# Attention phase: ordering the Scalar and Vector engines' reads of the shared misc PSUM bank (query keep and flipped-sum keep)

A Trainium2 kernel in raw Bass, reviewed for correctness before it was run.

## The reference

~~~python
import numpy as np
import jax
import jax.numpy as jnp
def _softmax(x, axis=-1):
    return jax.nn.softmax(x, axis=axis)
def _gelu(x):
    return jax.nn.gelu(x, approximate=True)
def _silu(x):
    return jax.nn.silu(x)
def _sigmoid(x):
    return jax.nn.sigmoid(x)
def _layernorm(x, axis=-1, eps=1e-05):
    m = jnp.mean(x, axis=axis, keepdims=True)
    v = jnp.var(x, axis=axis, keepdims=True)
    return (x - m) / jnp.sqrt(v + eps)
def _scatter_add(tgt, idx, src, axis=0):
    return tgt.at[idx].add(src)
def _segment_sum(src, seg, n):
    return jax.ops.segment_sum(src, seg, n)
kernel_name = 'mk_seq_postln_d1_jaxref_r4_65d54b'
def setup_inputs(seed: int=0):
    np.random.seed(seed)
    _w = jnp.asarray
    def _L0_attn_setup():
        import jax, jax.numpy as jnp
        import numpy as np
        D_MODEL = 256
        N_HEAD = 16
        HEAD_DIM = D_MODEL // N_HEAD
        EPS = 1e-06
        B, T = (4, 256)
        def _eml(x, agg, eps=EPS):
            return jnp.log(jnp.abs(x) + eps) - jnp.log(agg + eps)
        def _split_heads(t):
            b, s, _ = t.shape
            return t.reshape(b, s, N_HEAD, HEAD_DIM).transpose(0, 2, 1, 3)
        key = jax.random.key(seed)
        k0, k1, k2, k3 = jax.random.split(key, 4)
        x = jax.random.normal(k0, (B, T, D_MODEL), dtype=jnp.float32)
        bound = 0.1 / np.sqrt(D_MODEL)
        w_qkv = jax.random.uniform(k1, (3 * D_MODEL, D_MODEL), jnp.float32, -bound, bound)
        w_ky = jax.random.uniform(k2, (D_MODEL, D_MODEL), jnp.float32, -bound, bound)
        w_proj = jax.random.uniform(k3, (D_MODEL, D_MODEL), jnp.float32, -bound, bound)
        return {'x': x, 'w_qkv': w_qkv, 'w_ky': w_ky, 'w_proj': w_proj}
    _L0_attn_in = _L0_attn_setup()
    def _L0_ffn_setup():
        import jax, jax.numpy as jnp
        import numpy as np
        D_IN, D_HID = (256, 1024)
        def _ternary(key, shape):
            return jax.random.randint(key, shape, -1, 2).astype(jnp.float32)
        def _tlin(x, w, s):
            return jnp.einsum('bsi,oi->bso', x, w) * s
        key = jax.random.key(seed)
        ks = jax.random.split(key, 12)
        inv = lambda fan: 1.0 / np.sqrt(fan).astype(np.float32)
        return {'x': jax.random.normal(ks[0], (4, 512, D_IN), dtype=jnp.float32), 'w1_w': _ternary(ks[1], (D_HID, D_IN)), 'w1_s': jax.random.uniform(ks[2], (D_HID,), dtype=jnp.float32) * inv(D_IN), 'w2_w': _ternary(ks[3], (D_HID, D_IN)), 'w2_s': jax.random.uniform(ks[4], (D_HID,), dtype=jnp.float32) * inv(D_IN), 'h1_w': _ternary(ks[5], (D_HID, D_HID)), 'h1_s': jax.random.uniform(ks[6], (D_HID,), dtype=jnp.float32) * inv(D_HID), 'h2_w': _ternary(ks[7], (D_HID, D_HID)), 'h2_s': jax.random.uniform(ks[8], (D_HID,), dtype=jnp.float32) * inv(D_HID), 'w3_w': _ternary(ks[9], (D_IN, D_HID)), 'w3_s': jax.random.uniform(ks[10], (D_IN,), dtype=jnp.float32) * inv(D_HID)}
    _L0_ffn_in = _L0_ffn_setup()
    _d = {'L0_attn_x': _L0_attn_in['x'], 'L0_attn_w_qkv': _L0_attn_in['w_qkv'], 'L0_attn_w_ky': _L0_attn_in['w_ky'], 'L0_attn_w_proj': _L0_attn_in['w_proj'], 'L0_ffn_w1_w': _L0_ffn_in['w1_w'], 'L0_ffn_w1_s': _L0_ffn_in['w1_s'], 'L0_ffn_w2_w': _L0_ffn_in['w2_w'], 'L0_ffn_w2_s': _L0_ffn_in['w2_s'], 'L0_ffn_h1_w': _L0_ffn_in['h1_w'], 'L0_ffn_h1_s': _L0_ffn_in['h1_s'], 'L0_ffn_h2_w': _L0_ffn_in['h2_w'], 'L0_ffn_h2_s': _L0_ffn_in['h2_s'], 'L0_ffn_w3_w': _L0_ffn_in['w3_w'], 'L0_ffn_w3_s': _L0_ffn_in['w3_s']}
    _x0 = _d['L0_attn_x']
    _d['L0_attn_x'] = jax.random.normal(jax.random.fold_in(jax.random.key(seed), 1), (8, 512, 256), dtype=_x0.dtype)
    del _x0
    return _d
def reference(L0_attn_x, L0_attn_w_qkv, L0_attn_w_ky, L0_attn_w_proj, L0_ffn_w1_w, L0_ffn_w1_s, L0_ffn_w2_w, L0_ffn_w2_s, L0_ffn_h1_w, L0_ffn_h1_s, L0_ffn_h2_w, L0_ffn_h2_s, L0_ffn_w3_w, L0_ffn_w3_s):
    def _L0_attn_ref(x, w_qkv, w_ky, w_proj):
        import jax, jax.numpy as jnp
        import numpy as np
        D_MODEL = 256
        N_HEAD = 16
        HEAD_DIM = D_MODEL // N_HEAD
        EPS = 1e-06
        B, T = (4, 256)
        def _eml(x, agg, eps=EPS):
            return jnp.log(jnp.abs(x) + eps) - jnp.log(agg + eps)
        def _split_heads(t):
            b, s, _ = t.shape
            return t.reshape(b, s, N_HEAD, HEAD_DIM).transpose(0, 2, 1, 3)
        b, t, _ = x.shape
        qkv = x @ w_qkv.T
        q, k, v = jnp.split(qkv, 3, axis=-1)
        q, k, v = (_split_heads(q), _split_heads(k), _split_heads(v))
        scale = 1.0 / np.sqrt(HEAD_DIM)
        L = jnp.einsum('bhqd,bhkd->bhqk', q, k) * scale
        mask = jnp.tril(jnp.ones((t, t), dtype=L.dtype))[None, None]
        k_y = _split_heads(x @ w_ky.T)
        L_y = jnp.einsum('bhqd,bhkd->bhqk', q, k_y) * scale
        agg = jnp.sum(jnp.exp(jnp.clip(L_y, -15.0, 15.0)) * mask, axis=-1, keepdims=True) + EPS
        r = _eml(L, agg)
        w = jax.nn.softplus(r) * mask
        A = w / (jnp.sum(w, axis=-1, keepdims=True) + EPS)
        out = jnp.einsum('bhqk,bhkd->bhqd', A, v)
        out = out.transpose(0, 2, 1, 3).reshape(b, t, D_MODEL)
        return out @ w_proj.T
    def _L0_ffn_ref(x, w1_w, w1_s, w2_w, w2_s, h1_w, h1_s, h2_w, h2_s, w3_w, w3_s):
        import jax, jax.numpy as jnp
        import numpy as np
        D_IN, D_HID = (256, 1024)
        def _ternary(key, shape):
            return jax.random.randint(key, shape, -1, 2).astype(jnp.float32)
        def _tlin(x, w, s):
            return jnp.einsum('bsi,oi->bso', x, w) * s
        h = jax.nn.silu(_tlin(x, w1_w, w1_s)) * _tlin(x, w2_w, w2_s)
        h = jax.nn.gelu(_tlin(h, h1_w, h1_s), approximate=False)
        h = jax.nn.gelu(_tlin(h, h2_w, h2_s), approximate=False)
        return _tlin(h, w3_w, w3_s)
    x = L0_attn_x
    x = _layernorm(x + _L0_attn_ref(x, L0_attn_w_qkv, L0_attn_w_ky, L0_attn_w_proj), axis=-1)
    x = _layernorm(x + _L0_ffn_ref(x, L0_ffn_w1_w, L0_ffn_w1_s, L0_ffn_w2_w, L0_ffn_w2_s, L0_ffn_h1_w, L0_ffn_h1_s, L0_ffn_h2_w, L0_ffn_h2_s, L0_ffn_w3_w, L0_ffn_w3_s), axis=-1)
    return x
_drawn_inputs = setup_inputs
def setup_inputs(seed=0):
    import zlib
    import numpy as np
    out = dict(_drawn_inputs(seed))
    spreads = {}
    factors = {'L0_attn_w_qkv': 8.0,
     'L0_attn_w_ky': 8.0,
     'L0_attn_w_proj': 8.0,
     'L0_ffn_w1_w': 8.0,
     'L0_ffn_w1_s': 8.0,
     'L0_ffn_w2_w': 8.0,
     'L0_ffn_w2_s': 8.0,
     'L0_ffn_h1_w': 8.0,
     'L0_ffn_h1_s': 8.0,
     'L0_ffn_h2_w': 8.0,
     'L0_ffn_h2_s': 8.0,
     'L0_ffn_w3_w': 8.0,
     'L0_ffn_w3_s': 8.0}
    for name, (base, spread) in spreads.items():
        noise = np.random.default_rng([zlib.crc32(name.encode()), seed]).standard_normal(out[name].shape)
        drawn = base * np.exp(spread * noise) if base else spread * noise
        out[name] = jnp.asarray(drawn.astype(out[name].dtype))
    for name, factor in factors.items():
        out[name] = (out[name] * factor).astype(out[name].dtype)
    return out
~~~

## The kernel before

This version failed with a data race:

~~~text
PsumBankConflict: PSUM bank conflict (core 0): Activation READ(misc_bank) and the earlier DVE READ(misc_bank) both use PSUM bank 7, partitions 0-31, and nothing orders them: the earlier instruction is DVE instruction #9 and engine Activation is only synchronized with DVE instructions through #8. Two engines may not access one 2048-byte PSUM bank within the same 32-partition quadrant at the same time, reads included and whether or not their bytes overlap (here partitions 0-127 on DVE and 0-127 on Activation): the bank is one single-ported RAM per partition and the hardware does not arbitrate. On trn2 the NEFF runs to completion and NRT reports TRAINIUM_NC_ERROR_TYPE_PSUM_COLLISION (NRT_EXEC_COMPLETED_WITH_ERR, code 1004), a colliding read can return corrupted data and a colliding Activation or DVE write is mostly dropped; measured for every pairing of a PE write, an Activation read or write and a DVE read or write in one block, clean across quadrants and across banks. Order the two with a semaphore wait, or put them on different banks. (neuron-cc's scheduler fences such pairs, in a pass concourse does not run; Tile serializes the accesses to each PSUM bank.)
[cut]
~~~

Parts that the change does not touch are left out, as marked.

~~~python
import math
from contextlib import ExitStack
import numpy as np
import concourse.bass as bass
from concourse import mybir
F32 = mybir.dt.float32
F32R = mybir.dt.float32r
I32 = mybir.dt.int32
ALU = mybir.AluOpType
ACT = mybir.ActivationFunctionType
AX = mybir.AxisListType
P = 128
BATCH, T, D = 8, 512, 256
H, HD = 16, 16
F = 1024
TI = T // P
DT = D // P
FT = F // P
HU = H // 2
PAIRS = HU // 2
UNITS = 2 * BATCH
SW = 32
QUAD = P // SW
ONE, EXP = HD, HD + 1
EPS = 1e-6
LN_EPS = 1e-5
CLIP = 15.0
FF_COLS = {}
# ... lines 29 to 32 left out
FF_TOTAL = _at
PIECE = 512
PIECES = FF_TOTAL // PIECE
STEPS = 4
LN_STEPS = 3 * TI + 1
ATT_STEPS = 4
CHUNKS = 3
BEATS = 2 * CHUNKS
LAG = BEATS + CHUNKS
CHUNK_TILES = (((0, 0),), ((0, 3), (P, 1)), ((0, 2),))
CHUNK_COLS = (512, 512, 256)
DIAGONALS = (1, 2, 1)
KEEP_FROM = (P, 0, P)
RING = 3
BANK_PAIRS = 3
FIRST_CHECK = 3
class Unit:
    def __init__(self, batch, half):
        self.batch, self.half = batch, half
        self.index = 2 * batch + half
    def shift(self, n):
        half = self.half + n
        return Unit(self.batch + half // 2, half % 2)
# ... lines 56 to 62 left out
def attention_phase(nc, a, x1, wf, differ_sum):
    with ExitStack() as ctx:
        def sb(name, shape, dt=F32):
            return ctx.enter_context(nc.sbuf_tensor(name, shape, dt))
        def sem(name):
            return ctx.enter_context(nc.semaphore(name))
        score = ctx.enter_context(nc.psum_tensor("score_banks", [P, 2 * BANK_PAIRS, T], F32))
        acc = ctx.enter_context(nc.psum_tensor("acc_bank", [P, T], F32))
        misc = ctx.enter_context(nc.psum_tensor("misc_bank", [P, T], F32))
# ... lines 72 to 112 left out
        xq_in, xv_in, xn_in = sem("xq_in"), sem("xv_in"), sem("xn_in")
        q_ready, ky_ready, k_ready, v_ready = sem("q_ready"), sem("ky_ready"), sem("k_ready"), sem("v_ready")
        q0_made, q1_made, ky_made, k_made, v_made = sem("q0_made"), sem("q1_made"), sem("ky_made"), sem("k_made"), sem("v_made")
        y_scores, w_scores = sem("y_scores"), sem("w_scores")
        exp_done, e_clipped, e_masked, e_summed = sem("exp_done"), sem("e_clipped"), sem("e_masked"), sem("e_summed")
        abs_done, ln_done, w_summed = sem("abs_done"), sem("ln_done"), sem("w_summed")
        acc_copied, acc_flipped = sem("acc_copied"), sem("acc_flipped")
        agg_kept, att_kept = sem("agg_kept"), sem("att_kept")
        cols_step = sem("cols_step")
        spread_ready, qc_made = sem("spread_ready"), sem("qc_made")
# ... lines 123 to 142 left out
        def weights_of(k, t):
            return (k.shift(-1), t - CHUNKS) if t >= CHUNKS else (k.shift(-2), t + CHUNKS)
        def y_pair(t, i):
            return (4 * t + i) % BANK_PAIRS
# ... lines 147 to 150 left out
        def landed(k, s):
            f, of = (k.index - FIRST_CHECK, s - 1) if s else (k.index - FIRST_CHECK - 1, STEPS - 1)
            return piece_in[of % 2], 32 * f + 16 * (of // 2) + 16
        def of_quad(cols, g):
            return cols.rearrange("p i (r g) -> p i r g", g=2)[:, :, :, g]
        ALL, NONE = (0, 1, 2, 3, 4, 5), ()
        def run(slot, fori):
            slot(Unit(0, 0), w=NONE, before=(False, False))
            slot(Unit(0, 1), w=(3, 4, 5), before=(True, False), x=1)
            slot(Unit(1, 0))
            slot(Unit(1, 1), x=2, divide=0, check="first")
# ... lines 162 to 164 left out
            slot(Unit(BATCH - 1, 0), out=BATCH - 3, first_in_loop=True, check="last")
            slot(Unit(BATCH - 1, 1), project=False, divide=BATCH - 2, norm=BATCH - 3)
            slot(Unit(BATCH, 0), y=False, project=False, out=BATCH - 2)
            slot(Unit(BATCH, 1), y=False, project=False, w=(0, 1, 2), before=(False, True), divide=BATCH - 1, norm=BATCH - 2)
            slot(Unit(BATCH + 1, 0), y=False, project=False, w=NONE, before=(False, False), out=BATCH - 1)
            slot(Unit(BATCH + 1, 1), y=False, project=False, w=NONE, before=(False, False), norm=BATCH - 1)
        def sums_of(t, y, w, before):
            return before if t == 0 else (y, t - 1 in w)
        def beat_before(k, t):
            return (k, t - 1) if t else (k.shift(-1), BEATS - 1)
        @block.sync
        def _(sp):
            sp.dma_start(xq[:], a["xt"][0]).then_inc(xq_in, 16)
            for n in range(3):
                sp.dma_start(w_raw[:, :, n, :], a["w4"][:, :, n, :]).then_inc(kind_in[n], 16)
            sp.dma_start(ident[:], a["ident"]).then_inc(consts_in, 16)
            sp.dma_start(w_in[:, :, 3, :], a["w4"][:, :, 3, :]).then_inc(kind_in[3], 16)
            sp.dma_start(wp[:], a["wp"]).then_inc(consts_in, 16)
            sp.dma_start(tri[:], a["tri"]).then_inc(consts_in, 16)
            sp.dma_start(count[:], a["count"]).then_inc(consts_in, 16)
            def load_piece(k, s, check):
                n = STEPS * (k.index - FIRST_CHECK) + s
                if check != "last":
                    reach_alone(sp, piece_compared, n - 1, sp_passed)
                    reach_alone(sp, wf_copied, 16 * (n - 1), sp_passed)
                    sp.dma_start(piece[s % 2][:], a["wf"][n]).then_inc(piece_in[s % 2], 16)
                if check != "first" or s > 0:
                    reach_alone(sp, *landed(k, s), sp_passed)
                    sp.dma_start(wf[n - 1], piece[(s - 1) % 2][:]).then_inc(wf_copied, 16)
            def slot(k, y=True, x=None, out=None, norm=None, check=None, **_):
                if y and k.half == 0:
                    reach_alone(sp, k_ready, k.index, sp_passed)
                    sp.dma_start(xv[:], a["xt"][k.batch]).then_inc(xv_in, 16)
                if x is not None:
                    reach_alone(sp, q_ready, 2 * x, sp_passed)
                    sp.dma_start(xq[:], a["xt"][x]).then_inc(xq_in, 16)
                if check:
                    load_piece(k, 0, check)
                if out is not None:
                    reach_alone(sp, x1_stored, 16 * out, sp_passed)
                    sp.dma_start(res[:], a["xn"][out]).then_inc(xn_in, 16)
                if check and check != "last":
                    load_piece(k, 1, check)
                if norm is not None:
                    reach_alone(sp, ln_step, LN_STEPS * (norm + 1), sp_passed)
                    sp.dma_start(x1[norm], res[:]).then_inc(x1_stored, 16)
                if check and check != "last":
                    load_piece(k, 2, check)
                    load_piece(k, 3, check)
            run(slot, sp.Fori)
            sp.wait_ge(x1_stored, 16 * BATCH)
            sp.wait_ge(wf_copied, 16 * PIECES)
        @block.gpsimd
        def _(pool):
            for t in range(2):
                nc.gpsimd.memset(v_aug[t][:, :, :, HD:SW], 0.0)
            nc.gpsimd.memset(minus_half[:], -0.5)
            nc.gpsimd.memset(sum_exp[:], 0.0).then_inc(made_once, 1)
            pool.wait_ge(made_once, 1)
            for t in range(2):
                nc.gpsimd.memset(v_aug[t][:, :, :, ONE:ONE + 1], 1.0)
            nc.gpsimd.memset(sum_exp[:, EXP:EXP + 1], 1.0).then_inc(made_once, 1)
            def mask_e(k, t):
                reach_alone(pool, e_clipped, y_beat(k, t) + 1, pool_passed)
                n = DIAGONALS[t % CHUNKS]
                tiles = e_ring[:, t % RING, :, 0:P * n].rearrange("p h (b c) -> p h b c", b=n)
                nc.gpsimd.affine_select(out=tiles, in_=tiles, compare_op=ALU.is_ge, fill=0.0, base=0,
                                        pattern=[[0, QUAD], [0, n], [1, P]], channel_multiplier=-1).then_inc(e_masked, 1)
            def base_times(b):
                reach(pool, v_sum_copied, 2 * (b + 1))
                reach(pool, base_made, 2 * (b + 1))
                reach(pool, turned, 2 * b)
                nc.gpsimd.tensor_tensor(base_v[:].rearrange("p i h d -> p (i h) d"), v_sum[:].rearrange("p i h d -> p (i h) d"),
                                        base[:].rearrange("p i h -> p (i h)").unsqueeze(2).to_broadcast([P, TI * H, HD]),
                                        ALU.mult).then_inc(base_step, 1)
                nc.gpsimd.tensor_tensor(base_sum[:], base[:], count[:].unsqueeze(2).to_broadcast([P, TI, H]),
                                        ALU.mult).then_inc(base_step, 1)
            def slot(k, y=True, divide=None, norm=None, **_):
                for t in range(BEATS):
                    if t == 0 and divide is not None:
                        base_times(divide)
                    if y:
                        mask_e(k, t)
                    if t == 0 and norm is not None:
                        norm_root(nc, pool, norm, norm_tiles)
            run(slot, pool.Fori)
        @block.scalar
        def _(act):
            nc.scalar.preload_act_table_set("natural_log_exp_and_others")
            def natural_order(n):
                act.wait_ge(kind_in[n], 16)
                for kt in range(DT):
                    for half in range(2):
                        m = slice(P * half, P * half + P)
                        nc.scalar.copy(w_in[:, kt, n, m].rearrange("p (q r d) -> p q r d", q=PAIRS, r=2),
                                       w_raw[:, kt, n, m].rearrange("p (r d q) -> p q r d", r=2, d=HD)).then_inc(kind_made, 1)
            def q_keep(u):
                reach(act, q_ready, u.index + 1)
                reach(act, y_scores, BEATS * (u.index - 1))
                reach(act, qc_made, 2 * (u.index - 1))
                nc.scalar.mul(q[0][u.half][:], misc[:], in_quad[:, 0:1]).then_inc(q0_made, 1)
            def ky_keep(u):
                reach(act, ky_ready, u.index + 1)
                reach(act, y_scores, BEATS * (u.index - 1))
                nc.scalar.copy(ky[u.half][:], misc[:]).then_inc(ky_made, 1)
            def k_keep(u):
                reach(act, k_ready, u.index + 1)
                reach(act, w_scores, BEATS * (u.index - 1))
                nc.scalar.copy(key[u.half][:], misc[:]).then_inc(k_made, 1)
            def v_keep(u):
                reach(act, v_ready, u.index + 1)
                reach(act, w_summed, BEATS * (u.index - 1))
                reach(act, v_sum_ready, u.index - 1)
                nc.scalar.copy(v_aug[u.half][:, :, :, 0:HD],
                               misc[:].rearrange("p (i h d) -> p i h d", i=TI, h=HU)).then_inc(v_made, 1)
            def exps(k, t):
                cols = CHUNK_COLS[t % CHUNKS]
                reach(act, e_summed, y_beat(k, t) - RING + 1)
                reach(act, y_scores, y_beat(k, t) + 1)
                for i in range(2):
                    nc.scalar.activation(e_ring[:, t % RING, 2 * i:2 * i + 2, 0:cols], pair_banks(y_pair(t, i), cols),
                                         ACT.Exp).then_inc(exp_done, 1)
            def logs(k, t):
                cols = CHUNK_COLS[t % CHUNKS]
                reach(act, abs_done, 2 * w_beat(k, t) + 2)
                tiles = w_ring[:, t % RING, :, 0:cols]
                nc.scalar.activation(tiles, tiles, ACT.Ln, bias=1.0).then_inc(ln_done, 1)
            def base_make(v):
                reach(act, cols_step, 4 * v.index + 4)
                if v.half == 0:
                    reach(act, base_step, 2 * v.batch)
                nc.scalar.activation(base[:, :, HU * v.half:HU * v.half + HU], c_cols[:, :, HU:2 * HU], ACT.Ln,
                                     bias=1.0, scale=EPS).then_inc(base_made, 1)
            def v_sum_keep(v):
                reach(act, v_sum_ready, v.index + 1)
                if v.half == 0:
                    reach(act, base_step, 2 * v.batch)
                nc.scalar.copy(v_sum[:, :, HU * v.half:HU * v.half + HU, :],
                               misc[:].rearrange("p (i h d) -> p i h d", i=TI, h=HU)).then_inc(v_sum_copied, 1)
            def turn_keep(b, ct):
                reach(act, turned, 2 * b + ct + 1)
                reach(act, proj_ready, 2 * b)
                nc.scalar.copy(att_t[:, ct, :], misc[:]).then_inc(turned_kept, 1)
            def copy_sums(k, g, sums):
                if sums[0]:
                    reach(act, e_summed, y_beat(k, CHUNKS * g + CHUNKS))
                if sums[1]:
                    reach(act, w_summed, w_beat(k, CHUNKS * g + CHUNKS))
                reach(act, acc_flipped, 2 * k.index + g)
                nc.scalar.copy(acc_copy[:], acc[:]).then_inc(acc_copied, 1)
            def keep_att(k, g):
                u, m = weights_of(k, CHUNKS * g)
                reach(act, acc_flipped, 2 * k.index + g + 1)
                if m == 0 and u.half == 0:
                    reach(act, att_step, ATT_STEPS * (u.batch - 1) + 2)
                sums = misc[:].rearrange("p (i r c) -> p i r c", i=TI, c=SW)
                heads = att_raw[:, :, HU * u.half:HU * u.half + HU, :].rearrange("p i (r g) c -> p i r g c", g=2)
                nc.scalar.copy(heads[:, :, :, m // CHUNKS, :], sums[:, :, :, 0:HD + 1]).then_inc(att_kept, 1)
            def piece_halve(k, s):
                n = STEPS * (k.index - FIRST_CHECK) + s - 1
                reach(act, *landed(k, s))
                reach(act, piece_compared, n)
                nc.scalar.copy(piece_hi[:], piece[(s - 1) % 2][:]).then_inc(piece_split, 1)
            def slot(k, y=True, project=True, w=ALL, before=(True, True), out=None, check=None, **_):
                for t in range(BEATS):
                    sums = sums_of(t, y, w, before)
                    if y:
                        exps(k, t)
                    if t == 0 and 3 in w:
                        v_sum_keep(k.shift(-1))
                    if t == 1 and before[1]:
                        keep_att(k.shift(-1), 1)
                    if t == 2 and 3 in w:
                        base_make(k.shift(-1))
                    if t == 4 and 0 in w:
                        keep_att(k, 0)
                    if t == 5 and y:
                        v_keep(k)
                    if sums[1]:
                        logs(*beat_before(k, t))
                    if t in (0, 1) and out is not None:
                        turn_keep(out, t)
                    if t == 3 and project:
                        ky_keep(k.shift(1))
                    if t == 4 and project:
                        q_keep(k.shift(1))
                    if t == 5 and y:
                        k_keep(k)
                    if t < STEPS and check and (check != "first" or t > 0) and (check != "last" or t == 0):
                        piece_halve(k, t)
                    if t == 0 and any(before):
                        copy_sums(k.shift(-1), 1, before)
                    if t == CHUNKS and (y or 0 in w):
                        copy_sums(k, 0, (y, 0 in w))
            natural_order(0)
            natural_order(2)
            act.wait_ge(quads_made, 3)
            q_keep(Unit(0, 0))
            ky_keep(Unit(0, 0))
            run(slot, act.Fori)
        @block.vector
        def _(dve):
            nc.vector.memset(differ_sum[:], 0.0).then_inc(differ_added, 1)
            def natural_order(n):
                dve.wait_ge(kind_in[n], 16)
                for kt in range(DT):
                    for half in range(2):
                        m = slice(P * half, P * half + P)
                        nc.vector.tensor_copy(w_in[:, kt, n, m].rearrange("p (q r d) -> p q r d", q=PAIRS, r=2),
                                              w_raw[:, kt, n, m].rearrange("p (r d q) -> p q r d", r=2, d=HD)).then_inc(kind_made, 1)
            def make_quads():
                dve.wait_ge(consts_in, 64)
                for g in range(2):
                    mine = ident[:].rearrange("p (r g d) -> p r g d", r=QUAD, g=2)[:, :, g, :]
                    nc.vector.tensor_reduce(in_quad[:, g:g + 1], mine, AX.XY, ALU.add).then_inc(quads_made, 1)
                dve.wait_ge(quads_made, 2)
                nc.vector.tensor_scalar(in_quad[:], in_quad[:], HD ** -0.5, None, ALU.mult).then_inc(quads_made, 1)
                dve.wait_ge(quads_made, 3)
            def make_keep():
                for at in range(0, T + P, P):
                    nc.vector.tensor_copy(keep[:, at:at + P], tri[:, min(at // (2 * P), 1), :]).then_inc(keep_made, 1)
                dve.wait_ge(keep_made, 5)
                nc.vector.tensor_scalar(keep[:], keep[:], 31, 31, ALU.logical_shift_left, ALU.arith_shift_right).then_inc(keep_made, 1)
                dve.wait_ge(keep_made, 6)
                nc.vector.tensor_scalar(keep[:], keep[:], 0x7FFFFFFF, None, ALU.bitwise_and).then_inc(keep_made, 1)
                dve.wait_ge(keep_made, 7)
            def q_keep(u):
                reach(dve, q_ready, u.index + 1)
                reach(dve, y_scores, BEATS * (u.index - 1))
                reach(dve, qc_made, 2 * (u.index - 1))
                nc.vector.tensor_scalar(q[1][u.half][:], misc[:], in_quad[:, 1:2], None, ALU.mult).then_inc(q1_made, 1)
            def clip(k, t):
                cols = CHUNK_COLS[t % CHUNKS]
                reach(dve, exp_done, 2 * y_beat(k, t) + 2)
                tiles = e_ring[:, t % RING, :, 0:cols]
                nc.vector.tensor_scalar(tiles, tiles, math.exp(CLIP), math.exp(-CLIP), ALU.min, ALU.max).then_inc(e_clipped, 1)
            def absolute(k, t):
                cols = CHUNK_COLS[t % CHUNKS]
                at = KEEP_FROM[t % CHUNKS]
                reach(dve, w_summed, w_beat(k, t) - RING + 1)
                reach(dve, w_scores, w_beat(k, t) + 1)
                for i in range(2):
                    nc.vector.tensor_tensor(w_ring[:, t % RING, 2 * i:2 * i + 2, 0:cols].bitcast(I32),
                                            pair_banks(w_pair(t, i), cols).bitcast(I32),
                                            keep[:, at:at + cols].unsqueeze(1).to_broadcast([P, 2, cols]),
                                            ALU.bitwise_and).then_inc(abs_done, 1)
            def keep_agg(k, g):
                reach(dve, acc_flipped, 2 * k.index + g + 1)
                reach(dve, base_made, k.index)
                sums = misc[:].rearrange("p (i r c) -> p i r c", i=TI, c=SW)
                nc.vector.tensor_scalar(of_quad(agg_eps[:, :, HU:2 * HU], g), sums[:, :, :, EXP], EPS, EPS,
                                        ALU.add, ALU.add).then_inc(agg_kept, 1)
            def factors(v):
                start = 4 * v.index
                reach(dve, agg_kept, 2 * (v.index + 1))
                reach(dve, spread_ready, v.index)
                nc.vector.tensor_scalar(agg_eps[:, :, 0:HU], agg_eps[:, :, HU:2 * HU], EPS, None, ALU.add).then_inc(cols_step, 1)
                reach(dve, cols_step, start + 1)
                nc.vector.reciprocal(c_cols[:], agg_eps[:]).then_inc(cols_step, 1)
                reach(dve, cols_step, start + 2)
                nc.vector.tensor_copy(c_spread[:], c_cols[:, :, 0:HU].unsqueeze(3).to_broadcast([P, TI, HU, HD])).then_inc(cols_step, 2)
            def qc_make(v):
                reach(dve, spread_ready, v.index + 1)
                reach(dve, q0_made, v.index + 1)
                reach(dve, q1_made, v.index + 1)
                reach(dve, w_scores, BEATS * (v.index - 1))
                for g in range(2):
                    nc.vector.tensor_tensor(qc[g][v.half][:], misc[:], q[g][v.half][:], ALU.mult).then_inc(qc_made, 1)
            def normalise(b):
                start = ATT_STEPS * b
                reach(dve, att_kept, 4 * (b + 1))
                reach(dve, base_step, 2 * (b + 1))
                reach(dve, turned, 2 * b)
                raw = att_raw[:].rearrange("p i h c -> p (i h) c")
                sums = base_v[:].rearrange("p i h d -> p (i h) d")
                nc.vector.scalar_tensor_tensor(out=att_den[:], in0=raw[:, :, ONE], scalar=EPS,
                                               in1=base_sum[:].rearrange("p i h -> p (i h)"),
                                               op0=ALU.add, op1=ALU.add).then_inc(att_step, 1)
                nc.vector.tensor_tensor(sums, sums, raw[:, :, 0:HD], ALU.add).then_inc(att_step, 1)
                reach(dve, att_step, start + 2)
                nc.vector.reciprocal(att_inv[:], att_den[:]).then_inc(att_step, 1)
                reach(dve, att_step, start + 3)
                nc.vector.tensor_tensor(sums, sums,
                                        att_inv[:].unsqueeze(2).to_broadcast([P, TI * H, HD]), ALU.mult).then_inc(att_step, 1)
            def residual(b, half):
                reach(dve, xn_in, 16 * (b + 1))
                reach(dve, proj_ready, 2 * b + half + 1)
                two = slice(2 * half, 2 * half + 2)
                nc.vector.tensor_tensor(res[:, two, :], misc[:].rearrange("p (i d) -> p i d", i=2), res[:, two, :],
                                        ALU.add).then_inc(res_made, 1)
            def compare_piece(k, s):
                f, of = (k.index - FIRST_CHECK, s - 1) if s else (k.index - FIRST_CHECK - 1, STEPS - 1)
                reach(dve, piece_split, STEPS * f + of + 1)
                reach(dve, differ_added, f + 1)
                nc.vector.scalar_tensor_tensor(out=piece_hi[:], in0=piece[of % 2][:], scalar=1.0, in1=piece_hi[:].bitcast(F32),
                                               op0=ALU.mult, op1=ALU.not_equal,
                                               accum_out=differ[:, of:of + 1]).then_inc(piece_compared, 1)
                if of == STEPS - 1:
                    reach(dve, piece_compared, STEPS * (f + 1))
                    nc.vector.tensor_tensor(differ_sum[:], differ_sum[:], differ[:], ALU.add).then_inc(differ_added, 1)
            def slot(k, y=True, project=True, w=ALL, before=(True, True), divide=None, out=None, norm=None, check=None, **_):
                for t in range(BEATS):
                    if t == 1 and before[0]:
                        keep_agg(k.shift(-1), 1)
                        factors(k.shift(-1))
                    if t == 2 and 3 in w:
                        qc_make(k.shift(-1))
                    if t == 3 and out is not None:
                        residual(out, 1)
                    if t == 4 and y:
                        keep_agg(k, 0)
                    if t == 1 and norm is not None:
                        norm_apply(nc, dve, norm, norm_tiles)
                    if y:
                        clip(k, t)
                    if t in w:
                        absolute(k, t)
                    if t == 2 and out is not None:
                        residual(out, 0)
                    if t == 4 and project:
                        q_keep(k.shift(1))
                    if t == 4 and out is not None:
                        reach(dve, res_made, 2 * out + 2)
                        norm_statistics(nc, dve, out, norm_tiles)
                    if t == 5 and divide is not None:
                        normalise(divide)
                    if t < STEPS and check and (check != "first" or t > 0) and (check != "last" or t == 0):
                        compare_piece(k, t)
            natural_order(1)
            make_quads()
            q_keep(Unit(0, 0))
            make_keep()
            run(slot, dve.Fori)
        @block.tensor
        def _(pe):
            misc_readers = []
            def take_misc(*readers):
                for s, count in misc_readers:
                    reach(pe, s, count)
                misc_readers[:] = readers
            def project_t(u, kind, x, done):
                m = slice(P * u.half, P * u.half + P)
                for kt in range(DT):
                    mm = nc.tensor.matmul(misc[:], w_in[:, kt, kind, m], x[:, kt, :], start=kt == 0, stop=kt == DT - 1)
                mm.then_inc(done, 1)
            def q_proj(u):
                take_misc((q0_made, u.index + 1), (q1_made, u.index + 1))
                reach(pe, xq_in, 16 * (u.batch + 1))
                project_t(u, 0, xq, q_ready)
            def ky_proj(u):
                take_misc((ky_made, u.index + 1))
                reach(pe, xq_in, 16 * (u.batch + 1))
                project_t(u, 1, xq, ky_ready)
            def k_proj(u):
                take_misc((k_made, u.index + 1))
                reach(pe, xv_in, 16 * (u.batch + 1))
                project_t(u, 2, xv, k_ready)
            def v_proj(u):
                take_misc((v_made, u.index + 1))
                reach(pe, xv_in, 16 * (u.batch + 1))
                m = slice(P * u.half, P * u.half + P)
                for i in range(TI):
                    tok = slice(P * i, P * i + P)
                    for kt in range(DT):
                        mm = nc.tensor.matmul(misc[:, tok], xv[:, kt, tok], w_in[:, kt, 3, m], start=kt == 0, stop=kt == DT - 1)
                mm.then_inc(v_ready, 1)
            def scores(t, pair, left, right):
                for at, j in CHUNK_TILES[t % CHUNKS]:
                    for r in range(QUAD):
                        mm = nc.tensor.matmul(score[:, 2 * pair(t, r // 2) + r % 2, at:at + T - P * j],
                                              left[lanes(r), P * j:P * j + P], right[lanes(r), P * j:T], start=True, stop=True)
                return mm
            def scores_y(k, t):
                n, m = y_beat(k, t), w_beat(k, t)
                reach(pe, q0_made, k.index + 1)
                reach(pe, q1_made, k.index + 1)
                reach(pe, ky_made, k.index + 1)
                reach(pe, exp_done, 2 * n)
                reach(pe, abs_done, 2 * m - 1)
                scores(t, y_pair, ky[k.half], q[t // CHUNKS][k.half]).then_inc(y_scores, 1)
            def scores_w(k, t, y):
# ... lines 546 to 549 left out
                reach(pe, abs_done, 2 * m)
                reach(pe, exp_done, 2 * n + 1 if y else BEATS * UNITS * 2)
                scores(t, w_pair, key[u.half], qc[at // CHUNKS][u.half]).then_inc(w_scores, 1)
            def sum_keys(t, ring, stationary, first, last):
# ... lines 554 to 570 left out
            def flip_sums(k, g, sums):
                n = 2 * k.index + g
                readers = []
                if sums[0]:
                    readers.append((agg_kept, n + 1))
                if sums[1]:
                    readers.append((att_kept, n - 2))
                take_misc(*readers)
                reach(pe, acc_copied, n + 1)
                for i in range(TI):
                    mm = nc.tensor.transpose(misc[:, P * i:P * i + P], acc_copy[:, P * i:P * i + P], ident[:])
                mm.then_inc(acc_flipped, 1)
            def spread_c(v):
                take_misc((qc_made, 2 * v.index + 2))
# ... lines 585 to 605 left out
            def project_out(b, half):
# ... lines 607 to 614 left out
                mm.then_inc(proj_ready, 1)
            def slot(k, y=True, project=True, w=ALL, before=(True, True), out=None, first_in_loop=False, **_):
                if first_in_loop:
                    misc_readers[:] = [(k_made, k.index)]
                for t in range(BEATS):
                    sums = sums_of(t, y, w, before)
                    last = beat_before(k, t)
                    if y:
                        scores_y(k, t)
                    if t == 0 and 3 in w:
                        sum_values(k.shift(-1))
                    if t == 1 and any(before):
                        flip_sums(k.shift(-1), 1, before)
                    if t == 2 and 3 in w:
                        spread_c(k.shift(-1))
                    if t == 3 and out is not None:
                        project_out(out, 1)
# ... lines 632 to 643 left out
                    if t == 3 and project:
                        ky_proj(k.shift(1))
                    if t == 4 and project:
                        q_proj(k.shift(1))
                    if t == 5 and y:
                        k_proj(k)
# ... lines 650 to 675 left out
def feed_forward_phase(nc, a, x1, wf, differ_sum, out):
    with ExitStack() as ctx:
        def sb(name, shape, dt=F32):
            return ctx.enter_context(nc.sbuf_tensor("f_" + name, shape, dt))
        def sem(name):
            return ctx.enter_context(nc.semaphore("f_" + name))
        def bank(name):
            return ctx.enter_context(nc.psum_tensor("f_" + name, [P, 512], F32))
        RING = 4
# ... lines 685 to 710 left out
        LAYER_TILES = 4 * FT
# ... lines 712 to 791 left out
        def _(dve):
# ... lines 793 to 814 left out
            def output(c, part):
# ... lines 816 to 831 left out
                if part == 6:
                    norm_apply(nc, dve, c, norm)
            def chunk(c, before=None):
                for m in range(FT):
                    gate(c, m)
                    if m > 0:
                        lo(c, m - 1, ha_hi, ha_lo)
                    if before is not None:
                        output(before, m)
                lo(c, FT - 1, ha_hi, ha_lo)
                for layer in (1, 2):
# ... lines 843 to 858 left out
        def _(pe):
# ... lines 860 to 869 left out
            def layers(dt):
                def both(out, weight, hi, lo, first, last, weight_left=True):
                    for n, half in enumerate((hi, lo)):
                        left, right = (weight, half) if weight_left else (half, weight)
                        mm = nc.tensor.matmul(out, left.bitcast(dt), right.bitcast(dt),
                                              start=first and n == 0, stop=last and n == 1)
                    return mm
                with pe.Fori(0, BATCH) as c:
# ... lines 878 to 889 left out
                    for layer, (name, hi, lo) in enumerate((("h1", ha_hi, ha_lo), ("h2", hb_hi, hb_lo))):
                        pe.wait_ge(w_in[name], 16)
                        for m in range(FT):
                            n = FT * layer + m
                            if n < RING:
                                pe.wait_ge(gate_done, FT * c + FT - 1 + n // 2)
                            else:
                                pe.wait_ge(gelu_done, 2 * FT * c + n - RING + 1)
                            for kt in range(FT):
# ... lines 899 to 923 left out
def build(nc, a, out):
    x1 = nc.dram_tensor("x1", [BATCH, P, TI, D], F32, kind="Internal").ap()
    wf = nc.dram_tensor("wf_copy", [PIECES, P, PIECE], F32, kind="Internal").ap()
    with nc.sbuf_tensor("differ_sum", [P, STEPS], F32) as differ_sum:
        attention_phase(nc, a, x1, wf, differ_sum)
        feed_forward_phase(nc, a, x1, wf, differ_sum, out)
def kernel(L0_attn_x, L0_attn_w_qkv, L0_attn_w_ky, L0_attn_w_proj, L0_ffn_w1_w, L0_ffn_w1_s, L0_ffn_w2_w,
# ... lines 931 to 957 left out
    a = {n[3:]: nc.dram_tensor(n, v.shape, mybir.dt.from_np(v.dtype), kind="ExternalInput").ap() for n, v in arrays.items()}
    out = nc.dram_tensor("out", (BATCH, T, D), F32, kind="ExternalOutput").ap()
# ... lines 960 to 962 left out
~~~

## The change

The attention phase sends projections, flipped sums, spreads and output tiles through one PSUM bank, `misc`. Two of its contents are read by both the Scalar and the Vector engine: the query projection and the flipped accumulator sums. The change puts those reads in sequence. The Vector query keep waits for the Scalar one through `q0_made`, and the Scalar `keep_att` waits for the Vector `keep_agg` through `agg_kept` whenever that flip also carries exponential sums, and otherwise waits directly for `acc_flipped`.

~~~diff
--- before.py
+++ after.py
@@ -311,11 +311,14 @@
                 if sums[1]:
                     reach(act, w_summed, w_beat(k, CHUNKS * g + CHUNKS))
                 reach(act, acc_flipped, 2 * k.index + g)
                 nc.scalar.copy(acc_copy[:], acc[:]).then_inc(acc_copied, 1)
-            def keep_att(k, g):
+            def keep_att(k, g, aggs):
                 u, m = weights_of(k, CHUNKS * g)
-                reach(act, acc_flipped, 2 * k.index + g + 1)
+                if aggs:
+                    reach(act, agg_kept, 2 * k.index + g + 1)
+                else:
+                    reach(act, acc_flipped, 2 * k.index + g + 1)
                 if m == 0 and u.half == 0:
                     reach(act, att_step, ATT_STEPS * (u.batch - 1) + 2)
                 sums = misc[:].rearrange("p (i r c) -> p i r c", i=TI, c=SW)
                 heads = att_raw[:, :, HU * u.half:HU * u.half + HU, :].rearrange("p i (r g) c -> p i r g c", g=2)
@@ -332,13 +335,13 @@
                         exps(k, t)
                     if t == 0 and 3 in w:
                         v_sum_keep(k.shift(-1))
                     if t == 1 and before[1]:
-                        keep_att(k.shift(-1), 1)
+                        keep_att(k.shift(-1), 1, before[0])
                     if t == 2 and 3 in w:
                         base_make(k.shift(-1))
                     if t == 4 and 0 in w:
-                        keep_att(k, 0)
+                        keep_att(k, 0, y)
                     if t == 5 and y:
                         v_keep(k)
                     if sums[1]:
                         logs(*beat_before(k, t))
@@ -388,9 +391,9 @@
                 dve.wait_ge(keep_made, 6)
                 nc.vector.tensor_scalar(keep[:], keep[:], 0x7FFFFFFF, None, ALU.bitwise_and).then_inc(keep_made, 1)
                 dve.wait_ge(keep_made, 7)
             def q_keep(u):
-                reach(dve, q_ready, u.index + 1)
+                reach(dve, q0_made, u.index + 1)
                 reach(dve, y_scores, BEATS * (u.index - 1))
                 reach(dve, qc_made, 2 * (u.index - 1))
                 nc.vector.tensor_scalar(q[1][u.half][:], misc[:], in_quad[:, 1:2], None, ALU.mult).then_inc(q1_made, 1)
             def clip(k, t):
~~~

## The check

The check is the build for the chip, then a run in the instruction-level simulator with its race detector on. The run must end, and the outputs must be finite and agree with the reference within bounds. The ways it can end:

A. it passes
B. a data race: two accesses to the same memory (SBUF, PSUM or DRAM) that nothing orders, a PSUM bank conflict among them
C. a semaphore race: a wait that different increments can meet, or an increment or clear that is not ordered with a wait and can change what the wait sees
D. deadlock or hang: instructions wait on each other for ever, whether the build finds the cycle, the simulator stops, or the run times out
E. NaN or inf turns up in an output or on the way
F. wrong values: finite, but they differ from the reference by more than the check allows
G. a read of memory that was never written or still holds another tile's data, or an access out of bounds
H. the build refuses the kernel: no space, an operand or instruction that the hardware rules do not allow, or a check of the builder such as low-precision accumulation
I. the chip stops the program with an error

## The review, before the run

**The reported conflict.** DVE #9 is the first `q_keep`: one memset, four `natural_order` copies and three `make_quads` instructions precede it. It read `misc` while ACT's `nc.scalar.mul(q[0]...)` read the same bank, because both waited only on `q_ready`. DVE now has `reach(dve, q0_made, u.index + 1)`. Only ACT's mul raises `q0_made`, once per unit, so the count names exactly that read. ACT waited on `q_ready` first, so the PE write stays ordered before the DVE read, transitively.

**Other contents of `misc` with two readers.** Going by the readers shown:
- ACT alone reads ky, k, v, v_sum and turned tiles.
- DVE alone reads the spread (`qc_make`) and projection (`residual`).
- Both engines read only q and the flip. The flip is the second pair fixed.

Between different contents, `take_misc` makes PE wait for every reader before it writes again. `q_proj` lists both q0 and q1, and `flip_sums` lists agg and att. `first_in_loop` restores `(k_made, k.index)`, which matches `k_proj` as the last user of the previous slot.

**Counts for `agg_kept`.** `keep_agg(k, g)` brings it to 2k+g+1, starting with slot 0, t=4 → 1 and slot 1, t=1 → 2. `keep_att(k.shift(-1), 1, before[0])` in slot k waits for 2k, which is what `keep_agg(k-1, 1)` gives.

**Edges of the run.**
- Slot 16 has `y=False` and default `before`. Its t=1 wait is 32, met by `keep_agg(15, 1)`. Its t=4 call passes `aggs=False` and waits `acc_flipped` 33.
- Slot 17 has `before=(False, True)`. It uses `acc_flipped` 34 and 35.
- The flags match the conditions under which DVE runs `keep_agg`, so no wait is left without an increment. `att_kept` still follows n-2: n=3 gives 1 and n=34 gives 32.

**New cycles at t=1.** ACT `keep_att` now needs DVE `keep_agg`.
- `keep_agg` heads DVE's t=1. The earlier t=0 work needs `exps(k,0)`, `scores_w(k,0)` and `piece_halve(k,0)`, all ahead of ACT's t=1 keep.
- `keep_agg` also waits `base_made` k-1, raised in slot k-1 at t=2.
- `flip_sums` needs `copy_sums(k-1,1)`, at ACT's t=0.

**New cycles at t=4.**
- `keep_agg(k,0)` needs `base_made` k, raised by `base_make(k-1)` at ACT t=2 of the same slot, before `keep_att`.
- DVE `q_keep(k+1)` needs ACT `q_keep` at t=4. That follows `keep_att` (needs DVE's first t=4 instruction) and `logs(k,3)` (needs `absolute(k,3)`). Both lie ahead of DVE's `q_keep`.
- `normalise` at t=5 needs `att_kept` from t=4, again backwards in order.

**Prologue.** DVE finishes `natural_order(1)` and `make_quads` before it waits on `q0_made`. ACT needs only `quads_made` 3 and `q_ready`. There is no cycle.

**Score banks.** Uses run 4t..4t+3 modulo three pairs, 24 per slot, so the rotation continues across slots. `exp_done` 2n, `abs_done` 2m-1, `abs_done` 2m and `exp_done` 2n+1 cover the four reuses. ACT and DVE reads of a pair are therefore separated by a PE write that waited for the earlier reader. `acc` has only ACT as a reader. Score, acc and misc use 6+1+1 = 8 banks.

**Semaphore races.** `q0_made` has one incrementing engine (ACT) and `agg_kept` has one (DVE). Each wait names an exact prefix.

**Numerics.** The change touches only ordering. Splitting the softplus into `Ln(1+EPS*c)` and `Ln(1+|L|/(a+EPS))` is exact algebra. The mask zeroes entries before `Ln(·+1)`.

**Least trusted.** The earlier run stopped at the ninth DVE instruction, so everything after it is unproven in this form. That includes the hidden parts of the PE slot and the feed-forward banks. A further ACT/DVE read pair in the feed-forward gate would show as the same conflict. The visible reuse counts there (`gate_done, FT * c + FT - 1 + n // 2`) are consistent with a four-bank ring at two banks per gate.

A 0.75, B 0.11, C 0.02, D 0.05, E 0.01, F 0.04, G 0.01, H 0.01, I 0.00

Forecast: A

## The result

The version passed the check. It also gave the right result on a Trainium2 chip.

## Why

**What the earlier run decides.** The version before the change stopped at a pair of reads: "Activation READ(misc_bank) and the earlier DVE READ(misc_bank)", with the DVE side at instruction #9. Counting DVE's prologue gives one memset, four copies in `natural_order(1)` and three instructions in `make_quads`. Number 9 is therefore `q_keep(Unit(0, 0))`. The message says Activation was synchronized only through #8, which fits `act.wait_ge(quads_made, 3)`. Both engines had waited on `q_ready`, which orders each read after the PE write but not the reads against each other. By the Trainium skill's PSUM page, two reads of one bank and quadrant by different engines at the same time already collide.

**The query pair.** DVE now runs `reach(dve, q0_made, u.index + 1)`. Only ACT's `nc.scalar.mul(q[0][u.half][:], misc[:], ...)` raises `q0_made`, once per unit, so the count names that read. ACT itself waited on `q_ready`, so DVE inherits the order after PE's projection. A wait for `u.index` would already be met before this unit's ACT read and would leave the pair unordered.

**The flipped sums.** `keep_agg` and `keep_att` both read `misc` after one flip and both waited on `acc_flipped`. In the code shown nothing else ordered them. Where `aggs` is set, ACT now waits on `agg_kept` at `2 * k.index + g + 1`. DVE raises it once per `keep_agg`, after its own `acc_flipped` wait, so the PE order carries over and ACT may drop the direct wait.

**The flag.** `keep_agg` runs under `y` at t=4 and under `before[0]` at t=1. These are exactly the values passed as `aggs`. It runs 16 times at t=4 (units 0 to 15) and 16 times at t=1 (slots 1 to 16), 32 in all. In slot 16, `keep_att(k, 0, y)` has `y=False` and waits for `acc_flipped`. An unconditional `agg_kept` wait there would ask for 33, which never comes, and ACT would hang.

**No new cycle.** At t=1, `keep_agg` is DVE's first instruction, and it needs `base_made` k-1, raised at ACT's t=2 of the slot before. At t=4 it needs `base_made` k, raised by `base_make` at ACT's t=2 of the same slot. That stands ahead of `keep_att` at t=4 in ACT's code. DVE's `q_keep` comes after its t=4 `keep_agg`, `clip` and `absolute`. ACT's `q_keep` comes after its t=4 `exps`, `keep_att` and `logs`. So DVE's new wait meets an ACT instruction that does not depend on DVE's `q_keep`.

**Reuse of the bank.** `take_misc` makes PE wait for the recorded readers before it writes again. `q_proj` records `q0_made` and `q1_made`; `flip_sums` records `agg_kept` and `att_kept`, the latter at n-2. The first `keep_att` belongs to n=3 and gives 1. The last belongs to n=34 and gives 32. Recording only the reader that now comes first (`q0_made` or `agg_kept`) could let PE overwrite the bank under the later one.

**What is not settled.** A version with only the `q_keep` wait was not run. That the flip pair would have been reported next follows from the code and the bank rule, not from a run. The left-out PE lines and most of the feed-forward phase are covered only by the pass and the chip run.

## On a chip

The Trainium skill's page "ScalarE: Activation LUTs" says the tables are fitted to error budgets, 400 ULP for exp, and advises measuring. Here the version also gave the right result on a Trainium2 chip, so for the inputs that were run those errors did not spoil the result.

## The review in hindsight

The forecast was right. The deciding step was to list the contents of `misc` by reader and conclude "Both engines read only q and the flip." This turned one reported pair into a complete search of the visible readers of `misc`, and showed that the edit covered both members.

The second decisive step was to compare the `aggs` flag with the conditions under which DVE runs `keep_agg`, with numbers at slots 16 and 17. That ruled out the hang such a conditional wait can bring. The cycle check at t=1 and t=4 followed code order on both engines and holds.

The remaining weight on B, for another read pair in the feed-forward phase, was fair, because the earlier run had stopped long before that phase. No real flaw stands out.

## What to carry to other kernels

When a PSUM conflict between two readers is reported, list every content of that bank with its readers and order each pair on different engines, not only the reported one. A common wait on the producer orders each reader after the write, but not one reader against the other. When one reader is made to wait for another that runs only on some trips, make the wait follow the same condition, keep a wait on the producer for the other trips, compare the total of increments with the last wait, and check that the awaited instruction stands early enough in its own engine's order.
